# A change to a kernel

A Trainium2 kernel in raw Bass for eight cores. Each change is traced through the code before it is run; then its result is given, and at the end why.

## The inputs

From the reference program:

~~~python
kernel_name = 'mk_decoder_postln_d2_seqx_r8_5637a0'
~~~

The reference program's inputs, by name, type and shape, before any split over the cores:

~~~text
x: float32 [32, 64, 128]
ctx_1024: float32 [32, 64, 128]
mask_BxS2_bf1: bool [32, 64]
L0_attn_Wq: float32 [128, 128]
L0_attn_bq: float32 [128]
L0_attn_Wk: float32 [128, 128]
L0_attn_bk: float32 [128]
L0_attn_Wv: float32 [128, 128]
L0_attn_bv: float32 [128]
L0_xattn_Wq: float32 [128, 128]
L0_xattn_bq: float32 [128]
L0_xattn_Wk: float32 [128, 128]
L0_xattn_bk: float32 [128]
L0_xattn_Wv: float32 [128, 128]
L0_xattn_bv: float32 [128]
L0_xattn_Wo: float32 [128, 128]
L0_xattn_bo: float32 [128]
L0_ffn_Wq: float32 [128, 128]
L0_ffn_bq: float32 [128]
L0_ffn_Wk: float32 [128, 128]
L0_ffn_bk: float32 [128]
L0_ffn_Wv: float32 [128, 128]
L0_ffn_bv: float32 [128]
L0_ffn_Wo: float32 [128, 128]
L0_ffn_bo: float32 [128]
L0_ffn_Wg: float32 [128, 8]
L0_ffn_bg: float32 [8]
L0_ffn_W1: float32 [8, 128, 512]
L0_ffn_b1: float32 [8, 512]
L0_ffn_W2: float32 [8, 512, 128]
L0_ffn_b2: float32 [8, 128]
L1_attn_w_qkv: float32 [128, 384]
L1_attn_b_qkv: float32 [384]
L1_attn_w_out: float32 [128, 128]
L1_attn_b_out: float32 [128]
L1_xattn_Wq: float32 [128, 128]
L1_xattn_bq: float32 [128]
L1_xattn_Wk: float32 [128, 128]
L1_xattn_bk: float32 [128]
L1_xattn_Wv: float32 [128, 128]
L1_xattn_bv: float32 [128]
L1_xattn_Wo: float32 [128, 128]
L1_xattn_bo: float32 [128]
L1_xattn_g0: float32 [128]
L1_xattn_b0: float32 [128]
L1_xattn_g1: float32 [128]
L1_xattn_b1: float32 [128]
L1_ffn_router_w: float32 [8, 128]
L1_ffn_w_gate: float32 [8, 256, 128]
L1_ffn_w_up: float32 [8, 256, 128]
L1_ffn_w_down: float32 [8, 128, 256]
~~~

## The kernel

This version passes the check below. Parts that the changes do not touch are left out, as marked.

~~~python
from contextlib import ExitStack
import concourse.bass as bass
from concourse import mybir
F32 = mybir.dt.float32
F16 = mybir.dt.float16
BF16 = mybir.dt.bfloat16
U8 = mybir.dt.uint8
ALU = mybir.AluOpType
ACT = mybir.ActivationFunctionType
AX = mybir.AxisListType.X
P = 128
D = 128
SEQ = 64
BATCH = 32
CORES = 8
CORE_SEQS = BATCH // CORES
TOKENS = CORE_SEQS * SEQ
TILES = TOKENS // P
PAIR = P // SEQ
HEADS = 16
HD = D // HEADS
GROUPS = 4
GH = HEADS // GROUPS
HALF = HEADS // 2 * SEQ
VW = HD + 1
E = 8
D0 = 512 // P
F1 = 256 // P
INNER = (D0, F1)
BANK = 512
RING = 4
HIDDEN = 6
BIASES, BIASED = 8, 3
LAG = 4
EPS = 1e-5
MHA_SCALE = float(HD) ** -0.5
ONE_SCALE = float(D) ** -0.5
ROPE_SCALE = 0.125
MASKED = -1e8
ATT = [["0q", "0k", "0v", "row 0v"],
       ["m0k", "m0v", "m2k", "m2v"],
       ["m0q", "m0o", "row m0o", "1q", "1k", "1v", "1o", "row 1v", "row 1o", "gate 0", "row gate"],
       ["m1q", "m1k", "m1v", "m1o", "row m1o", "m2q", "m2o", "row m2q", "row m2v", "row m2o", "row g0", "row b0", "row g1", "row b1",
        "gate 1"]]
def att_width(name):
    return E if "gate" in name else D
W_OF = {}
W_PARTS = [0]
for part in ATT:
    at = W_PARTS[-1]
    for name in part:
        W_OF[name] = at
        at += att_width(name)
    W_PARTS.append(at)
W_ATT = W_PARTS[-1]
W_UP0 = 0
W_DN0 = W_UP0 + E * D0 * D
W_GA1 = W_DN0 + E * D0 * D
W_UP1 = W_GA1 + E * F1 * D
W_DN1 = W_UP1 + E * F1 * D
W_MIX = W_DN1 + E * F1 * D
LOAD, PART = 2048, 512
COLS = ["0q", "0k", "0q partner", "0k partner", "m0k", "m2k", "m0q", "1q", "1k", "m1q", "m1k", "m2q", "m0v", "m1v"]
C_OF = {name: n for n, name in enumerate(COLS)}
C_B1 = len(COLS)
N_COLS = C_B1 + E * D0
K_ID, K_ROPE, K_BLOCK, K_GROUP = 0, P, P + SEQ, P + SEQ + GH
K_SIGN = K_GROUP + GROUPS
K_IOTA = K_SIGN + 1
K_ROPE_Q = K_IOTA + E
N_CONST = K_ROPE_Q + SEQ
H_X, H_CONST = 0, TOKENS
H_COLS = H_CONST + N_CONST
N_HEAD = H_COLS + N_COLS
CLOCK = {"start": (5, 0), "x0T": (1, 1), "v0": (2, 2), "o0": (1, 1), "v2ctx": (3, 3), "xT": (1, 1), "q": (1, 1), "m0.o": (0, 2),
# ... lines 76 to 78 left out
    def __init__(self, sem, steps, inc=1):
        self.sem, self.steps, self.inc, self.given = sem, list(steps), inc, 0
        self.value = {x: (n + 1) * inc for n, x in enumerate(self.steps)}
        assert len(self.value) == len(self.steps)
    def after(self, step):
        return self.sem, self.value[step]
    def done(self, step):
        assert self.steps[self.given] == step, (self.steps[self.given], step)
        self.given += 1
        return self.sem, self.inc
def tensor_steps():
    first = ["x0T", "qk0", "v0", "ctxT", "s0", "kctx", "pT0", "o0", "v2ctx"]
    heads = {m: [f"m{m}.xT", f"m{m}.q", f"m{m}.s0", f"m{m}.s1", f"m{m}.pT0", f"m{m}.pT1", f"m{m}.o", f"m{m}.oT", f"m{m}.w"]
             for m in range(3)}
    heads[1].insert(2, "m1.kv")
    heads[2].insert(2, "m2.qt")
    second = ["x2T", "qk1", "v1", "s1", "pT1", "o1", "w1", "zT", "g0", "gT", "gb"]
    return first + heads[0] + second + heads[1] + heads[2] + ["x6T", "g1"]
def q_by_scalar(m, i):
    return m == 1 or i == 1
def pt1_by_scalar(m, i):
    return m == 2 or i == 0
def scalar_steps(i):
    first = ["x0T", "ctxT", "p0", "k2", "pT0"]
    heads = {m: [f"m{m}.xT"] + [f"m{m}.q"] * q_by_scalar(m, i) + [f"m{m}.p0"] + ([f"m{m}.p1", f"m{m}.pt0"] if i else [f"m{m}.pt0", f"m{m}.p1"]) + [f"m{m}.pt1"] * pt1_by_scalar(m, i)
             + [f"m{m}.oT"] for m in range(3)}
    norm = {n: [f"{n}.ln", f"{n}.rstd"] for n in ("l0", "l1", "l2", "l3")}
    second = ["x2T", "q1", "p1", "pT1", "o1", "zT", "z16", "g0", "gT"]
    return (first + norm["l0"] + heads[0] + norm["l1"] + second + norm["l2"] + heads[1] + norm["l3"] + heads[2]
            + ["gelu", "x16", "x6T"])
def vector_steps(i):
    def norm(n, pool=False, affine=False):
        return [f"{n}.stats", f"{n}.var"] + [f"{n}.ve"] * pool + [f"{n}.a"] * affine + [n]
    first = ["q0", "k0", "v0", "nm0", "k0ctx", "vctx", "rec0", "y0"]
    heads = {m: [f"m{m}.q"] * (not q_by_scalar(m, i)) + ["m1.kbd", "m1.v"] * (m == 1) + ["m2.qt"] * (m == 2)
             + [f"m{m}.mx0", f"m{m}.sc0", f"m{m}.mx1", f"m{m}.sc1"] + [f"m{m}.pt1"] * (not pt1_by_scalar(m, i))
             + [f"m{m}.den", f"m{m}.o"] + ["m2.oq"] * (m == 2) for m in range(3)}
    second = ["k1", "v1", "xb", "nm1", "rec1", "z", "z16", "gnm", "grec", "gates0", "yx", "yb"]
    return (first + norm("l0") + ["v2ctx"] + heads[0] + norm("l1") + second + norm("l2") + heads[1] + norm("l3")
            + heads[2] + norm("la", True, True) + ["m2.shift", "m2.y"] + norm("lb", True, True) + norm("l4", True)
            + ["x16"] + norm("l5", True))
def pool_steps():
    return ["k0", "k2", "la", "lb", "l4", "l5"]
def build(nc, t):
    ctx = ExitStack()
    with ctx:
        def sb(name, shape, dt=F32):
            return ctx.enter_context(nc.sbuf_tensor(name, shape, dt))
        def sem(name):
            return ctx.enter_context(nc.semaphore(name))
        watt = sb("watt", [P, W_ATT])
        wmix32 = sb("wmix32", [P, W_MIX])
        wmix = sb("wmix", [P, 2, W_MIX], F16)
        head = sb("head", [P, N_HEAD])
        b2 = sb("b2", [E, D])
# ... lines 134 to 138 left out
        idle = sb("idle", [P, BANK], F16)
        kmask8 = sb("kmask8", [P, TOKENS], U8)
        kmask = sb("kmask", [P, TILES, P])
        ctx_low = sb("ctx_low", [P, TILES, P])
# ... lines 143 to 171 left out
        ge = sb("ge", [P, TILES, E])
        gates = sb("gates", [P, 2, TILES, E])
        gatesT = sb("gatesT", [E, TILES, P])
        gw = sb("gw", [P, 12, TILES, E])
        gm = sb("gm", [P, 8, TILES])
        x16 = sb("x16", [P, 2, 2, TOKENS], F16)
        h32 = sb("h32", [P, HIDDEN, TOKENS])
        h16 = sb("h16", [P, HIDDEN, 2, TOKENS], F16)
        banks = {x: [ctx.enter_context(nc.psum_tensor(f"bank_{x}{i}", [P, BANK], F32)) for i in range(TILES)] for x in "abcx"}
        head_in, ctx_in = sem("head_in"), sem("ctx_in")
# ... lines 182 to 205 left out
        y_full = Signal(sem("y_full"), experts)
        y_read = Signal(sem("y_read"), experts)
        gate_link = Signal(sem("gate_link"), range(22))
        gate_tanh = sem("gate_tanh")
        block = ctx.enter_context(nc.Block())
        def h32_after(c):
            return (h32_by_vector if c in h32_by_vector.value else h32_by_scalar).after(c)
        def lo_after(c):
            return (lo_by_v if c in lo_by_v.value else lo_by_pool).after(c)
        def used_after(c):
            f, n = c
            return h_used.after(c) if c in h_used.value else y_full.after((f, n // INNER[f]))
        def lockstep(chain):
            live = [chain(i) for i in range(TILES)]
            while live:
                live = [c for c in live if next(c, "ended") != "ended"]
        xs = head[:, H_X:H_X + TOKENS].rearrange("p (t d) -> p t d", t=TILES)
        kc = head[:, H_CONST:H_CONST + N_CONST]
        cols = head[:, H_COLS:H_COLS + N_COLS]
        def weight(name):
            return watt[:, W_OF[name]:W_OF[name] + att_width(name)]
        def parity(ap, u):
            return ap.rearrange("p (j u i) -> p u j i", u=2, i=HD)[:, u]
        def row(name):
            return weight("row " + name)
        def col(name):
            return cols[:, C_OF[name]:C_OF[name] + 1]
        def at_bank(x, i, a=0, n=P):
            return banks[x][i][:, a:a + n]
        def scores(i, hb):
            return banks["ab"[hb]][i][:].rearrange("p (h k) -> p h k", k=SEQ)
        def attended(i):
            return at_bank("b", i, 0, HEADS * VW).rearrange("p (h w) -> p h w", h=HEADS)
        def up_bank(n):
            return banks["ab"[n % 2]][n % RING // 2]
        def y_bank(e):
            return banks["x"][e % 2][:, 0:TOKENS]
        def by_seq(ap):
            return ap.rearrange("p (s k) -> p s k", s=PAIR)
        def blocks(ap):
            return ap.unsqueeze(1).broadcast_to([P, GH, P])
        block_mask = kc[:, K_BLOCK:K_BLOCK + GH].unsqueeze(2).broadcast_to([P, GH, P])
        group_mask = kc[:, K_GROUP:K_GROUP + GROUPS].unsqueeze(2).broadcast_to([P, GROUPS, P])
        @block.sync
        def _(sp):
            sp.dma_start(head[:], t["head"]).then_inc(head_in, 16)
            sp.dma_start(cs[:].rearrange("p t d -> p (t d)"), t["ctx"]).then_inc(ctx_in, 16)
            at = slice(W_PARTS[1], W_PARTS[2])
            sp.dma_start(watt[:, at], t["watt"][:, at]).then_inc(watt_in[1], 16)
            sp.dma_start(b2[:], t["b2"]).then_inc(b2_in, 16)
            for n in loads:
                if n == W_GA1 // LOAD:
                    sp.wait_ge(wmix_hi_in[loads[W_GA1 // LOAD - 1]], 16)
                sp.dma_start(wmix32[:, n * LOAD:(n + 1) * LOAD], t["wmix"][:, n * LOAD:(n + 1) * LOAD]).then_inc(wmix32_in[n], 16)
            for i in range(TILES):
                sp.wait_ge(*dve_did[i].after("l5"))
                sp.dma_start(t["out"][i * P:(i + 1) * P], xs[:, i]).then_inc(stored, 16)
            sp.wait_ge(stored, 16 * TILES)
        @block.tensor
        def _(pe):
            mm = nc.tensor.matmul
            def transpose(out, src, n=P):
                return nc.tensor.transpose(out, src, kc[0:n, K_ID:K_ID + n])
            def prod3(out, left, right, first=True, last=True, check=False):
                mm(out, left(0), right(0), start=first, stop=False, skip_group_check=check)
                mm(out, left(0), right(1), start=False, stop=False, skip_group_check=check)
                return mm(out, left(1), right(0), start=False, stop=last, skip_group_check=check)
            def keep_clock(step, i, x="a"):
                for _ in range(CLOCK[step][i]):
                    mm(banks[x][i][:], idle[:, 0:P], idle[:], start=True, stop=True)
            def project(out, name, src):
                return mm(out, weight(name), src, start=True, stop=True)
            def with_bias(out, name):
                mm(out, first_row[:], row(name), start=True, stop=False)
            def project_tokens(out, src, name):
                return mm(out, src, weight(name), start=True, stop=True)
            def values_of(out, name, src):
                for b in range(PAIR):
                    for u in range(2):
                        last = mm(out[64 * u:64 * u + 64, b * 64:(b + 1) * 64], src[:, b * SEQ:(b + 1) * SEQ], parity(weight(name), u),
                                  start=True, stop=True)
                return last
            def single(i, a):
                pe.wait_ge(*act_did[i].after("x2T" if a else "x0T"))
                if a == 0:
                    pe.wait_ge(rotated, 1)
                for n, (x, at) in enumerate((("x", P), ("c", 0))):
                    last = mm(at_bank(x, i, at), weight(f"1{'qk'[n]}") if a else rot[:, n * D:(n + 1) * D], xT[:, i], start=True, stop=True)
                last.then_inc(*pe_did[i].done(f"qk{a}"))
                for b in range(PAIR):
# ... lines 296 to 321 left out
                for b in range(PAIR):
                    at = slice(b * SEQ, (b + 1) * SEQ)
                    if a:
                        last = mm(at_bank("x", i)[:, at], v1[:, i, b], p1T[:, i, at], start=True, stop=True)
                    else:
                        last = mm(at_bank("x", i)[at], p1T[:, i, at], v1[:, i, b], start=True, stop=True)
                last.then_inc(*pe_did[i].done(f"o{a}"))
                keep_clock(f"o{a}", i)
                yield
                if a == 0:
                    pe.wait_ge(*act_did[i].after("k2"))
                    values_of(at_bank("c", i, 2 * P), "m2v", k2T[:, i]).then_inc(*pe_did[i].done("v2ctx"))
                    keep_clock("v2ctx", i)
                else:
                    pe.wait_ge(*act_did[i].after("o1"))
                    project_tokens(at_bank("c", i), oT[:, i], "1o").then_inc(*pe_did[i].done("w1"))
                    keep_clock("w1", i)
                yield
            def mha(i, m, normed):
# ... lines 341 to 352 left out
                if m == 0:
                    pe.wait_ge(masked, 4)
                    pe.wait_ge(*dve_did[i].after("vctx"))
                    for hb in range(2):
                        for b in range(PAIR):
                            at = slice(b * SEQ, (b + 1) * SEQ)
                            mm(banks["ab"[hb]][i][at, :], first_row16[:], amask[:, i, at].unsqueeze(1).broadcast_to([P, HEADS // 2, SEQ]),
                               start=True, stop=False, skip_group_check=True)
                yield
                pe.wait_ge(*(act_did if q_by_scalar(m, i) else dve_did)[i].after(f"m{m}.q"))
                pe.wait_ge(*(dve_did[i].after("m1.kbd") if m == 1 else pool_did[i].after(f"k{m}")))
                for g in range(GROUPS):
                    for b in range(PAIR):
# ... lines 366 to 371 left out
                def transposed(hb):
                    pe.wait_ge(*act_did[i].after(f"m{m}.p{hb}"))
                    for j in range(4):
                        last = transpose(at_bank("ca"[hb], i, j * P), probs[:, i, hb, j * P:(j + 1) * P])
                    last.then_inc(*pe_did[i].done(f"m{m}.pT{hb}"))
                def attend(hb):
                    pe.wait_ge(*(dve_did if hb and not pt1_by_scalar(m, i) else act_did)[i].after(f"m{m}.pt{hb}"))
                    for j in range(4):
                        for b in range(PAIR):
                            last = mm(at_bank("b", i, (4 * hb + j) * 2 * VW, 2 * VW)[64 * b:64 * b + 64], pt[:, i, hb, j * P + b * SEQ:j * P + (b + 1) * SEQ],
                                      vpad[m][:, i, b, 4 * hb + j].rearrange("p u w -> p (u w)"), start=True, stop=True)
                    if hb == 1:
                        last.then_inc(*pe_did[i].done(f"m{m}.o"))
                        keep_clock(f"m{m}.o", i)
                transposed(0)
                if i == 0:
                    keep_clock("s", i, "x")
                    for j in range(TILES):
                        with_bias(at_bank("x", j, 2 * P), f"m{m}o")
                        if m < 2:
                            mm(at_bank("x", j, 2 * P), xT[:, j], kc[:, K_ID:K_ID + P], start=False, stop=False)
                else:
                    yield
                transposed(1)
# ... lines 396 to 401 left out
                yield
                pe.wait_ge(*dve_did[i].after("la" if m == 2 else f"m{m}.o"))
                transpose(at_bank("c", i), zs[:, i] if m == 2 else os_[:, i].rearrange("p h d -> p (h d)")).then_inc(*pe_did[i].done(f"m{m}.oT"))
                keep_clock("oT", i)
                if m < 2:
# ... lines 407 to 437 left out
            def gate_biases(i):
                pe.wait_ge(*dve_did[i].after("gates0"))
                transpose(at_bank("c", i, 3 * P)[0:E], gates[:, 0, i]).then_inc(*pe_did[i].done("gT"))
                yield
            def add_gate_biases(i):
                pe.wait_ge(*act_did[i].after("gT"))
                pe.wait_ge(b2_in, 16)
                mm(at_bank("c", i), gatesT[:, i], b2[:], start=True, stop=True).then_inc(*pe_did[i].done("gb"))
                yield
            def before_mixture1(i):
                pe.wait_ge(watt_in[3], 16)
                yield from mha(i, 1, "l2")
                yield from mha(i, 2, "l3")
                if i == 0:
                    for step in ("m2.y", "lb"):
                        pe.wait_ge(*dve_did[i].after(step))
                        keep_clock(step, i)
                pe.wait_ge(*dve_did[i].after("l4"))
                transpose(at_bank("x", i), xs[:, i]).then_inc(*pe_did[i].done("x6T"))
                keep_clock("x6T", i)
                yield
            def gate_scores(i):
                pe.wait_ge(*act_did[i].after("x6T"))
                mm(at_bank("c", i, P, E), xT[:, i], weight("gate 1"), start=True, stop=True).then_inc(*pe_did[i].done("g1"))
                yield
            def mixture(f):
                inner, total = INNER[f], E * INNER[f]
                down = (W_DN0, W_DN1)[f]
                for i in range(TILES):
                    pe.wait_ge(*dve_did[i].after(("z16", "x16")[f]))
                if f:
                    lockstep(gate_scores)
                for n in range(total + LAG):
                    if n < total:
                        if n >= RING:
                            if f:
                                pe.wait_ge(*h32_by_vector.after((1, n - RING)))
                            else:
                                pe.wait_ge(*hi_done.after((0, n - RING)))
                                pe.wait_ge(*h32_after((0, n - RING)))
                        ups = (W_GA1, W_UP1) if f else (W_UP0,)
                        for k, first in enumerate(ups):
                            at = first + n * D
                            pe.wait_ge(*wmix_lo.after(at // PART))
                            last = prod3(up_bank(n)[:, k * TOKENS:(k + 1) * TOKENS], lambda h: wmix[:, h, at:at + D], lambda h: x16[:, f, h])
                        last.then_inc(*up_full.done((f, n)))
                    if f == 0 and n == BIASES:
                        lockstep(gate_biases)
                    if f == 0 and n == BIASES + 2:
                        lockstep(add_gate_biases)
                    if n >= LAG:
                        c = n - LAG
                        e = c // inner
                        if c % inner == 0 and e >= 2:
                            pe.wait_ge(*y_read.after((f, e - 2)))
                        at = down + c * D
                        pe.wait_ge(*wmix_lo.after(at // PART))
                        pe.wait_ge(*lo_after((f, c)))
                        for i in range(TILES):
                            last = prod3(y_bank(e)[:, i * P:(i + 1) * P], lambda h: h16[:, c % HIDDEN, h, i * P:(i + 1) * P], lambda h: wmix[:, h, at:at + D],
                                         first=c % inner == 0 and i == 0, last=c % inner == inner - 1, check=True)
                        if c % inner == inner - 1:
                            last.then_inc(*y_full.done((f, e)))
                            if f == 0 and e == E - 1:
                                for i in range(TILES):
                                    keep_clock("y", i)
                        else:
                            last.then_inc(*h_used.done((f, c)))
            lockstep(before_mixture0)
            mixture(0)
            lockstep(before_mixture1)
            mixture(1)
        @block.scalar
        def _(act):
            go = nc.scalar.activation
            def copied(i, step, dst, src):
                act.wait_ge(*pe_did[i].after(step))
                go(dst, src, ACT.Copy).then_inc(*act_did[i].done(step))
            def norm(i, name):
                act.wait_ge(*dve_did[i].after(f"{name}.var"))
                go(ve[:, i], mv[:, i, 1:2], ACT.Ln, bias=eps[:]).then_inc(*act_did[i].done(f"{name}.ln"))
                act.wait_ge(*act_did[i].after(f"{name}.ln"))
                go(rstd[:, i], ve[:, i], ACT.Exp, scale=-0.5).then_inc(*act_did[i].done(f"{name}.rstd"))
                yield
            def softmax(i, a):
                act.wait_ge(*dve_did[i].after(f"nm{a}"))
                go(p1[:, i], at_bank("x", i, 3 * P, SEQ), ACT.Exp, bias=sm[:, i, 1:2],
                   accum_out=sm[:, i, 2:3]).then_inc(*act_did[i].done(f"p{a}"))
                yield
                if a == 0:
                    act.wait_ge(*pe_did[i].after("kctx"))
                    go(k2T[:, i], at_bank("c", i, P), ACT.Identity, bias=col("m2k")).then_inc(*act_did[i].done("k2"))
                copied(i, f"pT{a}", p1T[:, i], at_bank("a", i, 2 * P)[0:SEQ])
                yield
            def mha(i, m):
# ... lines 533 to 541 left out
                def exp(hb):
                    act.wait_ge(*dve_did[i].after(f"m{m}.sc{hb}"))
                    go(probs[:, i, hb], probs[:, i, hb], ACT.Exp, scale=MHA_SCALE).then_inc(*act_did[i].done(f"m{m}.p{hb}"))
# ... lines 545 to 548 left out
                act.wait_ge(*pe_did[i].after(f"m{m}.pT0"))
                go(pt[:, i, 0], banks["c"][i][:], ACT.Copy).then_inc(*act_did[i].done(f"m{m}.pt0"))
                if i == 0:
                    exp(1)
                yield
                if pt1_by_scalar(m, i):
                    act.wait_ge(*pe_did[i].after(f"m{m}.pT1"))
                    go(pt[:, i, 1], banks["a"][i][:], ACT.Copy).then_inc(*act_did[i].done(f"m{m}.pt1"))
                    if m == 2 and i == TILES - 1:
                        nc.scalar.preload_act_table_set("gelu_and_others")
                    yield
                if m == 2 and i == 0:
                    yield
                if m < 2:
                    act.wait_ge(*pe_did[i].after(f"m{m}.oT"))
                    go(oT[:, i], at_bank("c", i), ACT.Identity, bias=col(f"m{m}v")).then_inc(*act_did[i].done(f"m{m}.oT"))
                    yield
                else:
                    copied(i, f"m{m}.oT", oT[:, i], at_bank("c", i))
            def before_mixture0(i):
# ... lines 569 to 592 left out
            def gate_biases(i):
                copied(i, "gT", gatesT[:, i], at_bank("c", i, 3 * P)[0:E])
                yield
            def before_mixture1(i):
                yield from norm(i, "l2")
                yield from mha(i, 1)
                yield from norm(i, "l3")
                yield from mha(i, 2)
                act.wait_ge(*pe_did[i].after("m2.w"))
                go(ys[:, i], at_bank("x", i, 2 * P), ACT.Gelu).then_inc(*act_did[i].done("gelu"))
                if i == TILES - 1:
                    nc.scalar.preload_act_table_set("silu_and_others")
                yield
                act.wait_ge(*pe_did[i].after("x6T"))
                go(x16[:, 1, 0, i * P:(i + 1) * P], at_bank("x", i), ACT.Copy).then_inc(*act_did[i].done("x16"))
                yield
                act.wait_ge(*dve_did[i].after("x16"))
                copied(i, "x6T", xT[:, i], at_bank("x", i))
                yield
            def mixture0():
                for n in range(E * D0):
                    c = (0, n)
                    bias = cols[:, C_B1 + n:C_B1 + n + 1]
                    act.wait_ge(*up_full.after(c))
                    if n >= HIDDEN:
                        act.wait_ge(*used_after((0, n - HIDDEN)))
                    go(h16[:, n % HIDDEN, 0], up_bank(n)[:, 0:TOKENS], ACT.Relu, bias=bias).then_inc(*hi_done.done(c))
                    if c in h32_by_scalar.value:
                        if n >= HIDDEN:
                            act.wait_ge(*lo_after((0, n - HIDDEN)))
                        go(h32[:, n % HIDDEN], up_bank(n)[:, 0:TOKENS], ACT.Relu, bias=bias).then_inc(*h32_by_scalar.done(c))
                    if n == BIASES:
                        lockstep(gate_biases)
            def mixture1():
                for n in range(E * F1 + 1):
                    if n < E * F1:
                        c = (1, n)
                        act.wait_ge(*up_full.after(c))
                        if n >= HIDDEN:
                            act.wait_ge(*lo_after((1, n - HIDDEN)))
                        go(h32[:, n % HIDDEN], up_bank(n)[:, 0:TOKENS], ACT.Silu).then_inc(*silu_done.done(c))
                    if n == 3:
                        act.wait_ge(*gate_link.after(12))
                        go(gw[:, 2:4], gw[:, 0:2], ACT.Tanh, scale=0.5).then_inc(gate_tanh, 1)
                    if n >= 1:
                        c = (1, n - 1)
                        act.wait_ge(*h32_by_vector.after(c))
                        if n - 1 >= HIDDEN:
                            act.wait_ge(*used_after((1, n - 1 - HIDDEN)))
                        go(h16[:, (n - 1) % HIDDEN, 0], h32[:, (n - 1) % HIDDEN], ACT.Copy).then_inc(*hi_done.done(c))
            def weights(n):
                at = slice(W_PARTS[n], W_PARTS[n + 1])
                act.dma_start(watt[:, at], t["watt"][:, at]).then_inc(watt_in[n], 16)
            weights(0)
            nc.scalar.preload_act_table_set("natural_log_exp_and_others")
            act.dma_start(kmask8[:], t["mask"]).then_inc(mask_in, 16)
            weights(2)
            weights(3)
            act.wait_ge(head_in, 16)
            lockstep(before_mixture0)
            mixture0()
            lockstep(before_mixture1)
            mixture1()
        @block.vector
        def _(dve):
            v = nc.vector
            tt, stt = v.tensor_tensor, v.scalar_tensor_tensor
            def norm_stats(i, name, src):
                v.bn_stats(stats[:, i], src).then_inc(*dve_did[i].done(f"{name}.stats"))
                dve.wait_ge(*dve_did[i].after(f"{name}.stats"))
                v.bn_aggr(mv[:, i], stats[:, i]).then_inc(*dve_did[i].done(f"{name}.var"))
            def norm(i, name, src, pool=False, gain=None, shift=None, dst=None):
                dst = xs[:, i] if dst is None else dst
                norm_stats(i, name, src)
                if pool:
                    dve.wait_ge(*dve_did[i].after(f"{name}.var"))
                    v.tensor_scalar(ve[:, i], mv[:, i, 1:2], EPS, None, ALU.add).then_inc(*dve_did[i].done(f"{name}.ve"))
                if gain is not None:
                    dve.wait_ge(*dve_did[i].after(f"{name}.var"))
                    stt(zs[:, i], src, mv[:, i, 0:1], gain, ALU.subtract, ALU.mult).then_inc(*dve_did[i].done(f"{name}.a"))
                yield
                dve.wait_ge(*(pool_did[i].after(name) if pool else act_did[i].after(f"{name}.rstd")))
                if gain is None:
                    last = v.tensor_scalar(dst, src, mv[:, i, 0:1], rstd[:, i], ALU.subtract, ALU.mult)
                else:
                    dve.wait_ge(*dve_did[i].after(f"{name}.a"))
                    last = stt(dst, zs[:, i], rstd[:, i], shift, ALU.mult, ALU.add)
                last.then_inc(*dve_did[i].done(name))
                yield
            def place_values(i, m, src, step):
                for u in range(2):
                    at = slice(64 * u, 64 * u + 64)
                    last = v.tensor_copy(vpad[m][at, i, :, :, u, 0:HD], src[at].rearrange("p (b j d) -> p b j d", b=PAIR, d=HD))
                last.then_inc(*dve_did[i].done(step))
            def single(i, a):
                dve.wait_ge(*pe_did[i].after(f"qk{a}"))
                if a == 0:
                    for n, (x, dst) in enumerate((("q", qT), ("k", kT))):
                        rope = kc[:, (K_ROPE_Q, K_ROPE)[n]:(K_ROPE_Q, K_ROPE)[n] + SEQ].unsqueeze(1).broadcast_to([P, PAIR, SEQ])
                        stt(by_seq(dst[:, i]), by_seq(at_bank("xc"[n], i, (P, 0)[n])), col(f"0{x}"), rope, ALU.add, ALU.mult).then_inc(*dve_did[i].done(f"{x}0"))
                else:
                    v.tensor_scalar(kT[:, i], at_bank("c", i), col("1k"), None, ALU.add).then_inc(*dve_did[i].done("k1"))
                dve.wait_ge(*pe_did[i].after(f"v{a}"))
                tt(v1[:, i], at_bank("a", i, 0, PAIR * D)[0:SEQ].rearrange("p (b d) -> p b d", b=PAIR), row(f"{a}v")[0:SEQ].unsqueeze(1).broadcast_to([SEQ, PAIR, D]),
                   ALU.add).then_inc(*dve_did[i].done(f"v{a}"))
                if a:
                    tt(zs[:, i], xs[:, i], row("1o"), ALU.add).then_inc(*dve_did[i].done("xb"))
                yield
                dve.wait_ge(*pe_did[i].after(f"s{a}"))
# ... lines 702 to 711 left out
            def mask():
                seqs = (lambda ap: ap.rearrange("p t (s k) -> p (t s) k", s=PAIR))
                dve.wait_ge(mask_in, 16)
                v.tensor_copy(kmask[:].rearrange("p t k -> p (t k)"), kmask8[:]).then_inc(masked, 1)
                dve.wait_ge(masked, 1)
                v.reduce_max(seq_any[:], seqs(kmask[:]), AX).then_inc(masked, 1)
                dve.wait_ge(masked, 2)
                tt(seqs(ctx_low[:]), seqs(kmask[:]), seq_any[:].unsqueeze(2).broadcast_to([P, TILES * PAIR, SEQ]), ALU.subtract).then_inc(masked, 1)
                dve.wait_ge(masked, 3)
                v.tensor_scalar(amask[:], ctx_low[:], -MASKED / MHA_SCALE, None, ALU.mult).then_inc(masked, 1)
            def context(i):
                dve.wait_ge(masked, 4)
                dve.wait_ge(*pe_did[i].after("kctx"))
                stt(k0T[:, i], at_bank("b", i, P), col("m0k"), kmask[:, i], ALU.add, ALU.mult).then_inc(*dve_did[i].done("k0ctx"))
                dve.wait_ge(filled, 3)
                place_values(i, 0, at_bank("b", i, 2 * P), "vctx")
                yield
            def mha(i, m):
                if not q_by_scalar(m, i):
                    dve.wait_ge(*pe_did[i].after(f"m{m}.q"))
                    stt(qz[:, i], blocks(at_bank("x", i, P)), col(f"m{m}q"), group_mask, ALU.add, ALU.mult).then_inc(*dve_did[i].done(f"m{m}.q"))
                if m == 1:
                    dve.wait_ge(*pe_did[i].after("m1.kv"))
                    stt(kbd[1][:, i], blocks(at_bank("c", i)), col("m1k"), block_mask, ALU.add, ALU.mult).then_inc(*dve_did[i].done("m1.kbd"))
                    place_values(i, 1, at_bank("c", i, P), "m1.v")
                if m == 2:
                    dve.wait_ge(*pe_did[i].after("m2.qt"))
                    dve.wait_ge(rotated, 4)
                    tt(qt[:, i], at_bank("c", i), row("m2q"), ALU.add).then_inc(*dve_did[i].done("m2.qt"))
                yield
                for hb in range(2):
# ... lines 743 to 748 left out
                if not pt1_by_scalar(m, i):
                    dve.wait_ge(*pe_did[i].after(f"m{m}.pT1"))
                    v.tensor_copy(pt[:, i, 1], banks["a"][i][:]).then_inc(*dve_did[i].done(f"m{m}.pt1"))
                if i or m < 2:
                    yield
                dve.wait_ge(*pe_did[i].after(f"m{m}.o"))
                v.reciprocal(rden[:, i], attended(i)[:, :, HD]).then_inc(*dve_did[i].done(f"m{m}.den"))
                dve.wait_ge(*dve_did[i].after(f"m{m}.den"))
                tt(os_[:, i], attended(i)[:, :, 0:HD], rden[:, i].unsqueeze(2).broadcast_to([P, HEADS, HD]), ALU.mult).then_inc(*dve_did[i].done(f"m{m}.o"))
                yield
            def residual(i, m, name):
                dve.wait_ge(*pe_did[i].after(f"m{m}.w"))
                yield from norm(i, name, at_bank("x", i, 2 * P))
            def before_mixture0(i):
                yield from single(i, 0)
                dve.wait_ge(*pe_did[i].after("o0"))
                stt(at_bank("x", i, 2 * P), at_bank("x", i), sm[:, i, 3:4], xs[:, i], ALU.mult, ALU.add).then_inc(*dve_did[i].done("y0"))
                dve.wait_ge(*dve_did[i].after("y0"))
                yield from norm(i, "l0", at_bank("x", i, 2 * P))
# ... lines 768 to 773 left out
                dve.wait_ge(*dve_did[i].after("xb"))
                stt(zs[:, i], at_bank("c", i), sm[:, i, 3:4], zs[:, i], ALU.mult, ALU.add).then_inc(*dve_did[i].done("z"))
                yield
                dve.wait_ge(*act_did[i].after("z16"))
# ... lines 778 to 783 left out
            def gates0(i):
                dve.wait_ge(*act_did[i].after("g0"))
                v.reciprocal(sm[:, i, 3:4], sm[:, i, 2:3]).then_inc(*dve_did[i].done("grec"))
                dve.wait_ge(*dve_did[i].after("grec"))
                v.tensor_scalar(gates[:, 0, i], ge[:, i], sm[:, i, 3:4], None, ALU.mult).then_inc(*dve_did[i].done("gates0"))
                yield
            def residuals(i):
                tt(ys[:, i], zs[:, i], xs[:, i], ALU.add).then_inc(*dve_did[i].done("yx"))
                yield
            def add_biases(i):
                dve.wait_ge(*pe_did[i].after("gb"))
                dve.wait_ge(*y_read.after((0, BIASED - 1)))
                tt(ys[:, i], ys[:, i], at_bank("c", i), ALU.add).then_inc(*dve_did[i].done("yb"))
                yield
            def weigh(f, e):
                dve.wait_ge(*y_full.after((f, e)))
                if e == 0:
                    if f == 0:
                        for i in range(TILES):
                            dve.wait_ge(*dve_did[i].after("yx"))
                    else:
                        dve.wait_ge(*gate_link.after(21))
                else:
                    dve.wait_ge(*y_read.after((f, e - 1)))
                    if f == 0 and e == BIASED:
                        for i in range(TILES):
                            dve.wait_ge(*dve_did[i].after("yb"))
                for i in range(TILES):
                    src = xs if f and e == 0 else ys
                    dst = at_bank("c", i, 2 * P) if f == 0 and e == E - 1 else ys[:, i]
                    last = stt(dst, y_bank(e)[:, i * P:(i + 1) * P], gates[:, f, i, e:e + 1], src[:, i], ALU.mult, ALU.add)
                last.then_inc(*y_read.done((f, e)))
            def mixture0():
                inner = D0
                for n in range(E * D0 + LAG):
                    c = (0, n)
                    if n == 3:
                        lockstep(residuals)
                    if c in h32_by_vector.value:
                        bias = cols[:, C_B1 + n:C_B1 + n + 1]
                        dve.wait_ge(*hi_done.after(c))
                        if n >= HIDDEN:
                            dve.wait_ge(*lo_after((0, n - HIDDEN)))
                        v.tensor_scalar(h32[:, n % HIDDEN], up_bank(n)[:, 0:TOKENS], bias, 0.0, ALU.add, ALU.max).then_inc(*h32_by_vector.done(c))
                    if c in lo_by_v.value:
                        dve.wait_ge(*hi_done.after(c))
                        dve.wait_ge(*h32_after(c))
                        tt(h16[:, n % HIDDEN, 1], h32[:, n % HIDDEN], h16[:, n % HIDDEN, 0], ALU.subtract).then_inc(*lo_by_v.done(c))
                    if n >= LAG and (n - LAG) % inner == inner - 1:
                        weigh(0, (n - LAG) // inner)
                        if (n - LAG) // inner == BIASED - 1:
                            lockstep(add_biases)
            def gates1():
                t1, t2, one1, one2, lg, ab, k1, k2, masked, tmp = (gw[:, n] for n in (0, 1, 4, 5, 6, 7, 8, 9, 10, 11))
                tanhs, kept = gw[:, 2:4], gw[:, 8:10]
                m1, m2, c1, c2, r1, r2 = (gm[:, n] for n in (0, 1, 2, 3, 6, 7))
                iota = kc[:, K_IOTA:K_IOTA + E].unsqueeze(1).broadcast_to([P, TILES, E])
                def spread(ap):
                    return ap.unsqueeze(2).broadcast_to([P, TILES, E])
                def first_of(vals, top, c, onehot, n):
                    tt(onehot, vals, spread(top), ALU.is_equal).then_inc(*gate_link.done(n))
                    dve.wait_ge(*gate_link.after(n))
                    stt(tmp, onehot, -float(E), iota, ALU.mult, ALU.add).then_inc(*gate_link.done(n + 1))
                    dve.wait_ge(*gate_link.after(n + 1))
                    yield
                    v.tensor_reduce(c, tmp, AX, ALU.min).then_inc(*gate_link.done(n + 2))
                    dve.wait_ge(*gate_link.after(n + 2))
                    tt(onehot, tmp, spread(c), ALU.is_equal).then_inc(*gate_link.done(n + 3))
                    dve.wait_ge(*gate_link.after(n + 3))
                    yield
# ... lines 854 to 858 left out
                v.reduce_max(m1, lg, AX)
                stt(ab, lg, -1.0, lg, ALU.mult, ALU.max).then_inc(*gate_link.done(1))
                dve.wait_ge(*gate_link.after(1))
                yield
                yield from first_of(lg, m1, c1, one1, 2)
                tt(t1, lg, spread(m1), ALU.subtract)
                stt(masked, one1, -1e30, lg, ALU.mult, ALU.add).then_inc(*gate_link.done(6))
                dve.wait_ge(*gate_link.after(6))
                v.reduce_max(m2, masked, AX)
# ... lines 868 to 873 left out
                dve.wait_ge(*gate_link.after(12))
                stt(k1, k1, -0.02, t1, ALU.mult, ALU.is_le)
                stt(k2, k2, -0.02, t2, ALU.mult, ALU.is_le).then_inc(*gate_link.done(13))
                dve.wait_ge(*gate_link.after(13))
                yield
                dve.wait_ge(gate_tanh, 1)
                v.tensor_scalar(gw[:, 10:12], tanhs, -1.0, 1.0, ALU.mult, ALU.add)
                v.tensor_scalar(tanhs, tanhs, 1.0, None, ALU.add).then_inc(*gate_link.done(14))
                dve.wait_ge(*gate_link.after(14))
                yield
                v.reciprocal(gw[:, 10:12], gw[:, 10:12])
                tt(kept, kept, tanhs, ALU.mult).then_inc(*gate_link.done(15))
                dve.wait_ge(*gate_link.after(15))
                yield
                tt(kept, kept, gw[:, 10:12], ALU.mult).then_inc(*gate_link.done(16))
                dve.wait_ge(*gate_link.after(16))
                yield
                v.reduce_sum(gm[:, 4:6], kept, AX).then_inc(*gate_link.done(17))
                dve.wait_ge(*gate_link.after(17))
                yield
                v.reciprocal(gm[:, 6:8], gm[:, 4:6]).then_inc(*gate_link.done(18))
                dve.wait_ge(*gate_link.after(18))
                yield
                tt(one1, one1, spread(r1), ALU.mult).then_inc(*gate_link.done(19))
                tt(one2, one2, spread(r2), ALU.mult).then_inc(*gate_link.done(20))
                dve.wait_ge(*gate_link.after(20))
                tt(gates[:, 1], one1, one2, ALU.add).then_inc(*gate_link.done(21))
                yield
            def mixture1():
                inner = F1
                gating = gates1()
                for _ in range(3):
                    next(gating)
                for n in range(E * F1 + LAG):
                    if n < E * F1:
                        c = (1, n)
                        dve.wait_ge(*silu_done.after(c))
                        tt(h32[:, n % HIDDEN], up_bank(n)[:, TOKENS:2 * TOKENS], h32[:, n % HIDDEN], ALU.mult).then_inc(*h32_by_vector.done(c))
                    for _ in range({0: 3, 1: 1, 3: 3, 4: 9}.get(n, 0)):
                        next(gating, None)
                    if n >= LAG and (n - LAG) % inner == inner - 1:
                        weigh(1, (n - LAG) // inner)
            def before_mixture1(i):
                if i == 0:
                    dve.wait_ge(watt_in[3], 16)
                    tt(row("m2q"), row("m2q"), row("m2v"), ALU.add).then_inc(rotated, 1)
                dve.wait_ge(*y_read.after((0, E - 1)))
                yield from norm(i, "l2", at_bank("c", i, 2 * P))
                yield from mha(i, 1)
                yield from residual(i, 1, "l3")
                yield from mha(i, 2)
                flat = os_[:, i].rearrange("p h d -> p (h d)")
                dve.wait_ge(*dve_did[i].after("m2.o"))
                tt(flat, flat, qt[:, i], ALU.add).then_inc(*dve_did[i].done("m2.oq"))
                dve.wait_ge(*dve_did[i].after("m2.oq"))
                yield from norm(i, "la", flat, pool=True, gain=row("g0"), shift=row("b0"), dst=zs[:, i])
                if i == 0:
                    yield
                tt(cs[:, i], xs[:, i], row("b1"), ALU.add).then_inc(*dve_did[i].done("m2.shift"))
                dve.wait_ge(*act_did[i].after("gelu"))
                tt(ys[:, i], ys[:, i], zs[:, i], ALU.add).then_inc(*dve_did[i].done("m2.y"))
                dve.wait_ge(*dve_did[i].after("m2.y"))
                yield from norm(i, "lb", ys[:, i], pool=True, gain=row("g1"), shift=cs[:, i], dst=ys[:, i])
                dve.wait_ge(*dve_did[i].after("lb"))
                yield from norm(i, "l4", ys[:, i], pool=True)
                dve.wait_ge(*act_did[i].after("x16"))
                at = slice(i * P, (i + 1) * P)
                tt(x16[:, 1, 1, at], at_bank("x", i), x16[:, 1, 0, at], ALU.subtract).then_inc(*dve_did[i].done("x16"))
                yield
            def leave(i):
                dve.wait_ge(*y_read.after((1, E - 1)))
                yield from norm(i, "l5", ys[:, i], pool=True)
            v.memset(idle[:], 0.0).then_inc(idle_filled, 1)
# ... lines 947 to 950 left out
            tt(new[:, 0], old[:, 0], old[:, 1], ALU.subtract)
            tt(new[:, 1], old[:, 1], old[:, 0], ALU.add).then_inc(rotated, 1)
            stt(cols[:, at:at + 2], cols[:, partner:partner + 2], kc[:, K_SIGN:K_SIGN + 1], cols[:, at:at + 2], ALU.mult, ALU.add).then_inc(rotated, 1)
            v.tensor_scalar(col("1q"), col("1q"), ONE_SCALE, None, ALU.mult).then_inc(rotated, 1)
            dve.wait_ge(rotated, 3)
            lockstep(before_mixture0)
# ... lines 957 to 962 left out
        def _(pool):
            g = nc.gpsimd
            def split(n):
                at = slice(n * PART, (n + 1) * PART)
                pool.wait_ge(wmix32_in[n * PART // LOAD], 16)
                pool.wait_ge(wmix_hi_in[n * PART // LOAD], 16)
                g.tensor_tensor(wmix[:, 1, at], wmix32[:, at], wmix[:, 0, at], ALU.subtract).then_inc(*wmix_lo.done(n))
            def key_blocks(i, m):
                pool.wait_ge(*(act_did[i].after("k2") if m else dve_did[i].after("k0ctx")))
                g.tensor_tensor(kbd[m][:, i], blocks((k2T if m else k0T)[:, i]), block_mask, ALU.mult).then_inc(*pool_did[i].done(f"k{m}"))
            def power(i, name):
                pool.wait_ge(*dve_did[i].after(f"{name}.ve"))
                g.tensor_tensor(rstd[:, i], ve[:, i], half[:], ALU.pow).then_inc(*pool_did[i].done(name))
            def lo(f, n):
                c = (f, n)
                pool.wait_ge(*hi_done.after(c))
                pool.wait_ge(*h32_after(c))
                g.tensor_tensor(h16[:, n % HIDDEN, 1], h32[:, n % HIDDEN], h16[:, n % HIDDEN, 0], ALU.subtract).then_inc(*lo_by_pool.done(c))
            def load_hi(n):
                pool.dma_start(wmix[:, 0, n * LOAD:(n + 1) * LOAD], t["wmix"][:, n * LOAD:(n + 1) * LOAD]).then_inc(wmix_hi_in[n], 16)
            for m in range(3):
                g.memset(vpad[m][:].rearrange("p t b j u w -> p (t b j u w)"), 0.0)
# ... lines 985 to 1027 left out
def _arrays(inputs):
# ... lines 1029 to 1045 left out
    def att(name):
        return np.broadcast_to(bias[name[4:]][None], (P, att_width(name))) if name.startswith("row ") else proj[name]
    watt = np.concatenate([att(name) for part in ATT for name in part], axis=1)
    wmix = np.concatenate([
        f["L0_ffn_W1"].transpose(1, 0, 2).reshape(D, -1),
        f["L0_ffn_W2"].reshape(E, D0, P, D).transpose(2, 0, 1, 3).reshape(P, -1),
        f["L1_ffn_w_gate"].transpose(2, 0, 1).reshape(D, -1),
        f["L1_ffn_w_up"].transpose(2, 0, 1).reshape(D, -1),
        f["L1_ffn_w_down"].transpose(2, 0, 1).reshape(F1, P, E, D).transpose(1, 2, 0, 3).reshape(P, -1)], axis=1)
    assert watt.shape == (P, W_ATT) and wmix.shape == (P, W_MIX)
    cols = np.concatenate([np.stack([bias[x] for x in COLS], 1), f["L0_ffn_b1"].reshape(E * D0, P).T], axis=1)
    consts = np.zeros((P, N_CONST), np.float32)
# ... lines 1058 to 1069 left out
    mask = f["mask_BxS2_bf1"].view(np.uint8)
    shared = {"watt": watt, "wmix": wmix, "b2": f["L0_ffn_b2"]}
    def by_tile(a):
        return a.reshape(TILES, P, D).transpose(1, 0, 2).reshape(P, TOKENS)
# ... lines 1074 to 1079 left out
def kernel(**inputs):
    import numpy as np
    import concourse.bacc as bacc
    from concourse.bass_utils import run_bass_kernel_spmd
    nc = bacc.Bacc("TRN2", target_bir_lowering=False, num_devices=CORES)
    cores = [{"in_" + name: np.ascontiguousarray(a) for name, a in core.items()} for core in _arrays(inputs)]
    t = {name[3:]: nc.dram_tensor(name, a.shape, mybir.dt.from_np(a.dtype), kind="ExternalInput").ap() for name, a in cores[0].items()}
    t["out"] = nc.dram_tensor("out", (TOKENS, D), F32, kind="ExternalOutput").ap()
    build(nc, t)
    r = run_bass_kernel_spmd(nc, cores, core_ids=list(range(CORES)))
    return np.concatenate([core["out"].reshape(CORE_SEQS, SEQ, D) for core in r.results], axis=0)
~~~

## The check

Each version is built for the chip and then run in the instruction-level simulator with its race detector on. The run must end, and the outputs must be finite and agree with the reference within bounds. A version can fail by a data race, a semaphore race, a deadlock, NaN or inf, wrong values, a read of memory that it has not written, or a refusal by the build. The simulator fills memory that was never written with NaN and refuses most reads of bytes that still belong to an earlier tile.

## Change 1, to the kernel above

~~~diff
--- before.py
+++ after.py
@@ -30,6 +30,7 @@
 BANK = 512
 RING = 4
 HIDDEN = 6
+Y_RING = (2, 4)
 BIASES, BIASED = 8, 3
 LAG = 4
 EPS = 1e-5
@@ -238,8 +239,9 @@
             return at_bank("b", i, 0, HEADS * VW).rearrange("p (h w) -> p h w", h=HEADS)
         def up_bank(n):
             return banks["ab"[n % 2]][n % RING // 2]
-        def y_bank(e):
-            return banks["x"][e % 2][:, 0:TOKENS]
+        def y_bank(f, e):
+            n = e % Y_RING[f]
+            return banks["x"][n][:, 0:TOKENS] if n < 2 else banks["c"][n - 2][:, TOKENS:2 * TOKENS]
         def by_seq(ap):
             return ap.rearrange("p (s k) -> p s k", s=PAIR)
         def blocks(ap):
@@ -488,13 +490,13 @@
                     if n >= LAG:
                         c = n - LAG
                         e = c // inner
-                        if c % inner == 0 and e >= 2:
-                            pe.wait_ge(*y_read.after((f, e - 2)))
+                        if c % inner == 0 and e >= Y_RING[f]:
+                            pe.wait_ge(*y_read.after((f, e - Y_RING[f])))
                         at = down + c * D
                         pe.wait_ge(*wmix_lo.after(at // PART))
                         pe.wait_ge(*lo_after((f, c)))
                         for i in range(TILES):
-                            last = prod3(y_bank(e)[:, i * P:(i + 1) * P], lambda h: h16[:, c % HIDDEN, h, i * P:(i + 1) * P], lambda h: wmix[:, h, at:at + D],
+                            last = prod3(y_bank(f, e)[:, i * P:(i + 1) * P], lambda h: h16[:, c % HIDDEN, h, i * P:(i + 1) * P], lambda h: wmix[:, h, at:at + D],
                                          first=c % inner == 0 and i == 0, last=c % inner == inner - 1, check=True)
                         if c % inner == inner - 1:
                             last.then_inc(*y_full.done((f, e)))
@@ -631,7 +633,7 @@
                         if n >= HIDDEN:
                             act.wait_ge(*lo_after((1, n - HIDDEN)))
                         go(h32[:, n % HIDDEN], up_bank(n)[:, 0:TOKENS], ACT.Silu).then_inc(*silu_done.done(c))
-                    if n == 3:
+                    if n == 4:
                         act.wait_ge(*gate_link.after(12))
                         go(gw[:, 2:4], gw[:, 0:2], ACT.Tanh, scale=0.5).then_inc(gate_tanh, 1)
                     if n >= 1:
@@ -811,7 +813,7 @@
                 for i in range(TILES):
                     src = xs if f and e == 0 else ys
                     dst = at_bank("c", i, 2 * P) if f == 0 and e == E - 1 else ys[:, i]
-                    last = stt(dst, y_bank(e)[:, i * P:(i + 1) * P], gates[:, f, i, e:e + 1], src[:, i], ALU.mult, ALU.add)
+                    last = stt(dst, y_bank(f, e)[:, i * P:(i + 1) * P], gates[:, f, i, e:e + 1], src[:, i], ALU.mult, ALU.add)
                 last.then_inc(*y_read.done((f, e)))
             def mixture0():
                 inner = D0
@@ -909,10 +911,10 @@
                         c = (1, n)
                         dve.wait_ge(*silu_done.after(c))
                         tt(h32[:, n % HIDDEN], up_bank(n)[:, TOKENS:2 * TOKENS], h32[:, n % HIDDEN], ALU.mult).then_inc(*h32_by_vector.done(c))
-                    for _ in range({0: 3, 1: 1, 3: 3, 4: 9}.get(n, 0)):
+                    for _ in range({0: 1, 1: 1, 2: 1, 3: 1, 5: 1, 6: 2, 7: 2, 8: 2}.get(n, 0)):
                         next(gating, None)
-                    if n >= LAG and (n - LAG) % inner == inner - 1:
-                        weigh(1, (n - LAG) // inner)
+                    for e in {9: (0, 1), 10: (2,), 11: (3,), 13: (4,), 15: (5,), 17: (6,), 19: (7,)}.get(n, ()):
+                        weigh(1, e)
             def before_mixture1(i):
                 if i == 0:
                     dve.wait_ge(watt_in[3], 16)
~~~

### Trace

1. Hunks, in order.
   - Hunk 1: new constant `Y_RING = (2, 4)`.
   - Hunk 2: `y_bank(f, e)` uses slot `e % Y_RING[f]`. Slots 0 and 1 are `banks["x"][n][:, 0:256]`; slots 2 and 3 are `banks["c"][n-2][:, 256:512]`.
   - Hunk 3 (tensor): the reuse wait becomes `y_read.after((f, e - Y_RING[f]))`, and `prod3` writes `y_bank(f, e)`.
   - Hunk 4 (scalar): the tanh moves from n == 3 to n == 4.
   - Hunk 5 (vector): `weigh` reads `y_bank(f, e)`.
   - Hunk 6 (vector): the gating steps are spread differently, and `weigh(1, e)` runs from a dictionary.

2. Shapes. TOKENS = 4*64 = 256 and BANK = 512. Slot 2 is c0 columns 256 to 511 and slot 3 is c1 columns 256 to 511, each inside one 2 KiB bank. For f = 0, `e % 2` gives only x banks and the wait uses e - 2, so mixture 0 is unchanged. No memory is added, and the Vector engine reads one PSUM operand per `stt`, as it did from the x banks. Both call sites pass (f, e).

3. Does the start flag in bank c destroy anything? The first matmul of e = 2 has `first=c % inner == 0 and i == 0`, so tile 0 clears the written-bits of all of bank c0. Tile 1's first product has start False, meets clear bits and overwrites columns 384 to 511; its later products add. The Trainium skill's PSUM page states this for groups on disjoint columns. Only one y group is open per bank: c0 holds e = 2 and then 6, c1 holds 3 and then 7. The other data there is `at_bank("c", i, P, E)`, the gate scores at columns 128 to 135: a single closed matmul whose bytes a clear leaves alone. Harmless to values.

4. Can the PE write bank c while the Vector engine still reads gate scores from the same bank? That would be a bank conflict even at other columns. The read falls in gates1, whose opening lines are left out; the printed `v.reduce_max(m1, lg, AX)` consumes `lg`, and `dve.wait_ge(*gate_link.after(1))` follows. Three `next(gating)` calls run before the n loop, so the queue passes that wait before `h32_by_vector` for (1, 0). The first PE write to bank c is e = 2, c = 4, at n = 4 + LAG = 8. At n = 8 the PE first waits `h32_by_vector.after((1, 4))`. Ordered through the semaphore.

5. Older readers of bank c. `l2` reads c columns 256 to 383, `m2.qt` reads c on the Vector engine, and Scalar reads it for pt0 and m2.oT. Before mixture 1 the PE waits `dve_did[i].after("x16")`, and in `gate_scores` `act_did[i].after("x6T")`. In the step lists l2 and m2.qt come before x16, and m2.pt0 and m2.oT before x6T, on the same cumulative semaphores. All those reads are complete.

6. Slot reuse with E = 8, inner = 2.
   - e = 0..3: no reuse wait; the banks are x0, x1, c0, c1.
   - e = 4, c = 8, n = 12: waits y_read(1, 0).
   - e = 5, n = 14: waits y_read(1, 1).
   - e = 6, n = 16: waits y_read(1, 2), then writes c0.
   - e = 7, n = 18: waits y_read(1, 3), then writes c1.
   `last.then_inc(*y_read.done((f, e)))` sits on the second tile's `stt`. That could leave the first tile's read uncovered, but the Vector queue is strict FIFO on the skill's page and both reads precede the increment. The PE may write one ring bank while another is read; those are different banks.
   x0 and x1 at e = 0 and 1 also have their x6T readers behind the waits of step 5.

7. Do the gating steps suffice? Printed yields: one after link 1, two in the first `first_of`, then one each after 13, 14, 15, 16, 17, 18 and 21. The left-out block covers links 7 to 12, with a second `first_of` (two yields) and plausibly one more yield, making 13. The calls are 3 before the loop, then cumulatively n=0: 4, n=1: 5, n=2: 6, n=3: 7, n=5: 8, n=6: 10, n=7: 12, n=8: 14. Fourteen calls cover thirteen segments, so link 21 is issued at n = 8, and `weigh(1, 0)` waits on it at n = 9. One extra hidden yield would still be covered.

8. Can tanh and gating wait on each other? Scalar at n = 4 issues silu 4, then waits `gate_link.after(12)`. With the count of step 7, segment seven contains the wait on 12 and link 13. It runs at Vector n = 3, behind only silu 3, which Scalar has already issued. Segment eight, with `dve.wait_ge(gate_tanh, 1)`, runs at n = 5 after silu 5, which Scalar issues after tanh. No cycle.
   One additional hidden yield before link 12 would move it to n = 5, behind silu 5, and that would close a cycle. The hidden lines therefore matter. The old schedule (7 calls by n = 1, the next at n = 3, where tanh stood) and the new one (7 by n = 3, the next at n = 5, after tanh at 4) both put the boundary at call seven, consistent with thirteen yields. That count cannot be fully read from the printed lines, and nothing printed shows the extra yield.

9. Do the later `weigh` calls hang against the PE? At Vector n = 9, y_full for e = 0 and 1 comes from PE n = 5 and 7, neither needing y_read. At n = 10, e = 2 comes from c = 5 at PE n = 9. At n = 11, e = 3 comes from c = 7 at PE n = 11, whose up product needs h32 (1, 7), issued already. At n = 13, e = 4 comes from PE n = 13: it needs y_read(1, 0), issued at Vector n = 9, and lo of 9, which rests on hi 9 from Scalar n = 10 and on h32 9. Scalar n = 10 needs up 10 and lo 4, both upstream. At the end, e = 7 comes from c = 15 at PE n = 19 and is weighed at Vector n = 19; the loop runs to 16 + 4 - 1 = 19. The slot wait `used_after` rests on PE increments only.

10. Do semaphore orders hold? The dictionary weighs 0, 1, 2, ..., 7 once each, so `y_read.done` meets its steps in order. In `weigh(1, 1)`, right behind `weigh(1, 0)` at n = 9, `dve.wait_ge(*y_read.after((f, e - 1)))` separates the write and read of `ys`. The gate_link instructions keep their order; only their interleaving with h32 products changes, on different buffers. Tanh still reads `gw[:, 0:2]` after link 12 and writes `gw[:, 2:4]` before `gate_tanh`.

11. Weighing. The riskiest new access is the PE write into bank c at n = 8 beside the gate scores; it is closed by `pe.wait_ge(*h32_by_vector.after((1, n - RING)))`. The tanh position is the remaining doubt, because its yield count is partly hidden, though both schedules agree with it. The forecast is that the version passes.

Verdict before the run: it passes the check (chance of passing: 88 in 100).

### Result

The version passed the check. It also gave the right result on a Trainium2 chip.

## Why change 1 passed

A near version deadlocked:

~~~text
DeadlockException: Deadlock detected!
simulate(): machine quiescent with 8 timeline(s) still parked — deadlock:
  Core 0: DVE waits for ACT, ACT waits for DVE.
  Core 0: DVE is stuck at I-2235 (TensorScalarPtr, kernel.py:882): gate_tanh (Sem147) is 0 and must be >= 1. ACT I-1698 (Activation, kernel.py:638) would add 1, but comes 3 instructions after I-1693, where ACT is stuck.
  Core 0: ACT is stuck at I-1693 (Activation, kernel.py:644): hidden_by_vector (Sem138) is 20 and must be >= 21. DVE I-2239 (TensorTensor, kernel.py:913) would add 1, but comes 3 instructions after I-2235, where DVE is stuck; 11 more instructions would add to it.
[cut]
~~~

From that version to this one:

~~~diff
--- before.py
+++ after.py
@@ -634,5 +634,5 @@
                             act.wait_ge(*lo_after((1, n - HIDDEN)))
                         go(h32[:, n % HIDDEN], up_bank(n)[:, 0:TOKENS], ACT.Silu).then_inc(*silu_done.done(c))
-                    if n == 6:
+                    if n == 4:
                         act.wait_ge(*gate_link.after(12))
                         go(gw[:, 2:4], gw[:, 0:2], ACT.Tanh, scale=0.5).then_inc(gate_tanh, 1)
@@ -912,5 +912,5 @@
                         dve.wait_ge(*silu_done.after(c))
                         tt(h32[:, n % HIDDEN], up_bank(n)[:, TOKENS:2 * TOKENS], h32[:, n % HIDDEN], ALU.mult).then_inc(*h32_by_vector.done(c))
-                    for _ in range({0: 1, 1: 1, 2: 1, 3: 2, 4: 2, 5: 2, 6: 2, 7: 2, 8: 3}.get(n, 0)):
+                    for _ in range({0: 1, 1: 1, 2: 1, 3: 1, 5: 1, 6: 2, 7: 2, 8: 2}.get(n, 0)):
                         next(gating, None)
                     for e in {9: (0, 1), 10: (2,), 11: (3,), 13: (4,), 15: (5,), 17: (6,), 19: (7,)}.get(n, ()):
~~~

The tightest place is the handshake between `act.wait_ge(*gate_link.after(12))` before the tanh and `dve.wait_ge(gate_tanh, 1)` in `gates1`. Vector and Scalar each run in order, and Scalar also waits `h32_by_vector.after(c)` for (1, n - 1) on every trip from n = 1. The rule, from the code: Vector must not reach the `gate_tanh` wait before a product that Scalar needs in order to reach the tanh.

In the near version the calls are 3 before the loop, then 1, 1, 1, 2. The eighth therefore falls at n = 3, after product 3, and DVE is stuck there with `gate_tanh` at 0. Its tanh stood at `n == 6`. To get there, Scalar must pass its trip n = 5 copy, which waits for product (1, 4). The message shows this: ACT needs `hidden_by_vector` 21 and has 20, and the instruction that would add 1 comes 3 after DVE's stop. That 20 ends at product (1, 3): the instruction named and the 11 more that would add to the count are the 12 products (1, 4) to (1, 15).

Here the seventh call is at n = 3 and the eighth at n = 5, behind product 5. With `if n == 4:`, Scalar before the tanh needs only product (1, 2) and link 12, both available by Vector n = 3. The cycle cannot form. Restoring only one of the two lines was not run.

The trace in hindsight. The forecast was right. Steps 7 and 8 decided it: seven calls reach link 13, and the eighth holds the `gate_tanh` wait. Step 7 guessed one yield in the left-out part of `gates1`, and step 8 admitted that an extra yield would close a cycle. The near run settles this: DVE stops on `gate_tanh` at n = 3, where calls seven and eight stand, and product (1, 4) comes only 3 instructions later, too few for another gating segment in between. The stop is therefore in the eighth call, and seven calls precede that wait. The pass shows that the new calls reach link 21 in time for `weigh(1, 0)`. Step 4 also leaned on the left-out opening of `gates1` for the read of the gate scores; the detector reported no conflict there.

To carry over. When a change moves one side of a two-engine handshake inside software-pipelined loops, number the generator calls by trip, then check that everything the signalling engine needs to reach its increment is issued before the other engine's wait.
